# A change to a kernel

A Trainium2 kernel in Tile for eight cores. Each change is traced through the code before it is run; then its result is given, and at the end why.

## The inputs

From the reference program:

~~~python
kernel_name = 'mk_seq_preln_d1_jaxref_r8_f2b9a6'
_drawn_inputs = setup_float32
def setup_float32(seed: int=0):
    np.random.seed(seed)
    _w = jnp.asarray
    def _L0_attn_setup():
        import jax, jax.numpy as jnp
        import numpy as np
        D_MODEL = 256
        N_HEADS = 16
        N_KV = 4
        GROUP = N_HEADS // N_KV
        D_K = D_MODEL // N_HEADS
        D_V = D_MODEL // N_KV
        THETA = 10000.0
        Q_DIM = N_HEADS * D_K
        K_DIM = N_KV * D_K
        V_DIM = N_KV * D_V
        def _apply_rope(t, sin, cos):
            half = t.shape[-1] // 2
            x1, x2 = (t[..., :half], t[..., half:])
            rot = jnp.concatenate([-x2, x1], axis=-1)
            return t * cos + rot * sin
        key = jax.random.key(0)
        k1, k2, k3 = jax.random.split(key, 3)
        x = jax.random.normal(k1, (2, 256, D_MODEL), dtype=jnp.float32)
        W_attn = jax.random.normal(k2, (D_MODEL, Q_DIM + K_DIM + V_DIM), dtype=jnp.float32) * 0.02
        W_out = jax.random.normal(k3, (N_HEADS * D_V, D_MODEL), dtype=jnp.float32) * 0.02
        b_out = jnp.zeros((D_MODEL,), dtype=jnp.float32)
        return {'x': x, 'W_attn': W_attn, 'W_out': W_out, 'b_out': b_out}
    _L0_attn_in = _L0_attn_setup()
    def _L0_ffn_setup():
        import jax, jax.numpy as jnp
        import numpy as np
        EPS = 1e-08
        def _quantize(w):
            gamma = jnp.mean(jnp.abs(w))
            return jnp.clip(jnp.round(w / (gamma + EPS)), -1.0, 1.0)
        def _bitlinear(x, w):
            return jnp.matmul(x, _quantize(w).T)
        key = jax.random.key(0)
        k1, k2, k3, k4 = jax.random.split(key, 4)
        d, h = (256, 704)
        x = jax.random.normal(k1, (4, 256, d), dtype=jnp.float32)
        w1 = jax.random.normal(k2, (h, d), dtype=jnp.float32)
        w2 = jax.random.normal(k3, (h, d), dtype=jnp.float32)
        w3 = jax.random.normal(k4, (d, h), dtype=jnp.float32)
        return {'x': x, 'w1': w1, 'w2': w2, 'w3': w3}
    _L0_ffn_in = _L0_ffn_setup()
    _d = {'L0_attn_x': _L0_attn_in['x'], 'L0_attn_W_attn': _L0_attn_in['W_attn'], 'L0_attn_W_out': _L0_attn_in['W_out'], 'L0_attn_b_out': _L0_attn_in['b_out'], 'L0_ffn_w1': _L0_ffn_in['w1'], 'L0_ffn_w2': _L0_ffn_in['w2'], 'L0_ffn_w3': _L0_ffn_in['w3']}
    _x0 = _d['L0_attn_x']
    _d['L0_attn_x'] = jax.random.normal(jax.random.fold_in(jax.random.key(0), 1), (1, 2048, 256), dtype=_x0.dtype)
    del _x0
    return _d
def setup_float32(seed=0):
    import zlib
    import numpy as np
    out = dict(_drawn_inputs(seed))
    spreads = {'L0_attn_b_out': (0.0, 0.304)}
    factors = {'L0_attn_W_attn': 6.77, 'L0_attn_W_out': 7.555}
    for name, (base, spread) in spreads.items():
        noise = np.random.default_rng([zlib.crc32(name.encode()), seed]).standard_normal(out[name].shape)
        drawn = base * np.exp(spread * noise) if base else spread * noise
        out[name] = jnp.asarray(drawn.astype(out[name].dtype))
    for name, factor in factors.items():
        out[name] = (out[name] * factor).astype(out[name].dtype)
    return out
def setup_inputs():
    return {k: jnp.asarray(v).astype(jnp.bfloat16) for k, v in setup_float32(0).items()}
~~~

## The kernel

This version passes the check below. Parts that the changes do not touch are left out, as marked.

~~~python
from collections import deque
import numpy as np
import concourse.bass as bass
from concourse import mybir
F32 = mybir.dt.float32
BF16 = mybir.dt.bfloat16
F16 = mybir.dt.float16
ALU = mybir.AluOpType
ACTF = mybir.ActivationFunctionType
ENG = mybir.EngineType
D = 256
NH = 16
NG = 4
L = 2048
HID = 704
# ... lines 16 to 24 stand in the diff
        "L0_attn_x": (None, CORES, None),
        "L0_ffn_w1": (CORES, None),
        "L0_ffn_w2": (CORES, None),
        "L0_ffn_w3": (CORES, None),
    }
def _rope_table():
    inv = 1.0 / 10000.0 ** (np.arange(0, 16, 2, dtype=np.float32) / np.float32(16))
    fr = np.arange(L, dtype=np.float32)[:, None] * inv[None, :].astype(np.float32)
    s, c = np.sin(fr), np.cos(fr)
    return np.concatenate([c, c, -s, s], axis=1).astype(np.float32)
# ... lines 35 to 41 stand in the diff
    vf = cp.tile([128, 16, 4, 65], BF16, name="e_vf")
    identf = cp.tile([128, 128], F32, name="e_identf")
    xv = xall[:].rearrange("p r (t d) -> p (r t) d", t=2)
    rope_n = rope_d[:, :].rearrange("(n p) c -> p n c", p=128)
    out_n = out[0].rearrange("(n p) d -> p n d", p=128)
    nc.vector.tensor_copy(out=identf[:], in_=identh[:])
    nc.vector.memset(vf[:, :, :, 64:65], 1.0)
    def norm(src, name):
        st = ex.tile([128, 6], F32, name="e_st")
        mv = ex.tile([128, 2], F32, name="e_mv")
        ve = ex.tile([128, 1], F32, name="e_ve")
        rs = ex.tile([128, 1], F32, name="e_rs")
        xn = ex.tile([128, D], F16, name="e_xn")
        nc.vector.bn_stats(out=st[:], in_=src)
        nc.vector.bn_aggr(out=mv[:], in_=st[:])
        nc.vector.tensor_scalar(out=ve[:], in0=mv[:, 1:2], scalar1=1e-5, scalar2=None, op0=ALU.add)
        nc.gpsimd.tensor_tensor(out=rs[:], in0=ve[:], in1=nhalf[:], op=ALU.pow)
        nc.vector.tensor_scalar(
            out=xn[:], in0=src, scalar1=mv[:, 0:1], scalar2=rs[:], op0=ALU.subtract, op1=ALU.mult
        )
        p = psA.tile([128, 2, 128], F16, name="e_xT", tag="m")
        for k in range(2):
            nc.tensor.transpose(p[:, k], xn[:, k * 128 : (k + 1) * 128], identh[:])
        xT = ex.tile([128, 2, 128], F16, name="e_xTs")
        nc.vector.tensor_copy(out=xT[:], in_=p[:])
        return xT
    def load(n):
        x = ex.tile([128, D], BF16, name="e_x")
        nc.vector.tensor_copy(out=x[:], in_=xv[:, bass.ds(n, 1)].rearrange("p n d -> p (n d)"))
        rope = ex.tile([128, 32], F32, name="e_rope")
        nc.sync.dma_start(out=rope[:], in_=rope_n[:, bass.ds(n, 1)].rearrange("p n c -> p (n c)"))
        return x, rope
    def rotate(dst, src, rope):
        tmp = ex.tile([128, 4, 16], F32, name="e_tmp")
# ... lines 76 to 79 left out
        nc.vector.tensor_tensor(out=dst[:, :, 0:16], in0=src, in1=cosb, op=ALU.mult)
        nc.vector.tensor_tensor(out=tmp[:, :, 0:8], in0=src[:, :, 8:16], in1=s0, op=ALU.mult)
        nc.vector.tensor_tensor(out=tmp[:, :, 8:16], in0=src[:, :, 0:8], in1=s1, op=ALU.mult)
        nc.vector.tensor_tensor(out=dst[:, :, 0:16], in0=dst[:, :, 0:16], in1=tmp[:], op=ALU.add)
    with tc.For_i(0, 16, 1) as n:
        x, rope = load(n)
        xT = norm(x[:], "k")
        pk = psA.tile([128, 512], F32, name="e_pk", tag="acc0")
        for k in range(2):
            nc.tensor.matmul(pk[:, 0:320], xT[:, k], wa[:, k, 256:576], start=k == 0, stop=k == 1)
        kr = ex.tile([128, 4, 32], F32, name="e_kr")
        rotate(kr, pk[:, 0:64].rearrange("p (g d) -> p g d", d=16), rope)
        pt = psA.tile([128, 128], F32, name="e_kTp", tag="acc1")
        nc.tensor.transpose(pt[:], kr[:].rearrange("p g c -> p (g c)"), identf[:])
        nc.vector.tensor_copy(out=kT[:, bass.ds(n * 128, 128)], in_=pt[:])
        nc.vector.tensor_copy(
            out=vf[:, bass.ds(n, 1), :, 0:64].rearrange("p n g e -> p (n g) e"),
            in_=pk[:, 64:320].rearrange("p (g e) -> p g e", e=64),
        )
    with tc.For_i(0, 16, 1) as n:
        x, rope = load(n)
        xT = norm(x[:], "q")
        pq = psA.tile([128, 512], F32, name="e_pq", tag="acc0")
        for k in range(2):
            nc.tensor.matmul(pq[:, 0:256], xT[:, k], wa[:, k, 0:256], start=k == 0, stop=k == 1)
        qh = pq[:, 0:256].rearrange("p (g j d) -> p j g d", g=4, j=4)
        qT = ex.tile([128, 4, 128], F32, name="e_qT")
        for j in range(4):
            qr = ex.tile([128, 4, 32], F32, name="e_qr")
            rotate(qr, qh[:, j], rope)
            pt = psA.tile([128, 128], F32, name="e_qTp", tag="acc1")
            nc.tensor.transpose(pt[:], qr[:].rearrange("p g c -> p (g c)"), identf[:])
            nc.vector.tensor_copy(out=qT[:, j], in_=pt[:])
        ctx = ex.tile([128, NH, 64], BF16, name="e_ctx")
        for h in range(NH):
# ... lines 115 to 128 stand in the diff
            nc.vector.tensor_scalar(out=nm[:], in0=nm[:], scalar1=-0.25, scalar2=None, op0=ALU.mult)
            p = ex.tile([128, L], BF16, name="e_p")
# ... lines 131 to 137 stand in the diff
                )
            pT = ex.tile([128, 16, 128], BF16, name="e_pT")
            for b in range(2):
                pp = psA.tile([128, 8, 128], BF16, name="e_pTp", tag=f"acc{b}")
# ... lines 142 to 148 stand in the diff
            nc.vector.reciprocal(out=rl[:], in_=acc[:, 64:65])
            nc.vector.tensor_scalar(out=ctx[:, h], in0=acc[:, 0:64], scalar1=rl[:], scalar2=None, op0=ALU.mult)
        cp_ = psA.tile([128, 8, 128], BF16, name="e_cT", tag="m")
        for b in range(8):
# ... lines 153 to 159 stand in the diff
        nc.vector.tensor_tensor(out=y[:], in0=po[:, 0:256], in1=x[:], op=ALU.add)
        nc.vector.tensor_tensor(out=y[:], in0=y[:], in1=bo[:], op=ALU.add)
        yT = norm(y[:], "y")
        hid = ex.tile([128, HB, 128], F16, name="e_hid")
        for b in range(HB):
            pf = psA.tile([128, 2, 128], F32, name="e_pf", tag="acc0")
            for u, wq in enumerate((w1q, w2q)):
                for k in range(2):
                    nc.tensor.matmul(
                        pf[:, u], wq[:, k, b * 128 : b * 128 + 128], yT[:, k], start=k == 0, stop=k == 1
                    )
            th = ex.tile([128, 128], F32, name="e_th")
            nc.scalar.activation(out=th[:], in_=pf[:, 0], func=ACTF.Tanh, scale=0.5)
            nc.vector.scalar_tensor_tensor(
                out=hid[:, b], in0=th[:], scalar=1.0, in1=pf[:, 1], op0=ALU.add, op1=ALU.mult
            )
        p3 = psA.tile([128, 512], F32, name="e_p3", tag="acc1")
        for b in range(HB):
            nc.tensor.matmul(p3[:, 0:256], hid[:, b], w3q[:, b], start=b == 0, stop=b == HB - 1)
        o = ex.tile([128, D], BF16, name="e_o")
        nc.vector.scalar_tensor_tensor(
            out=o[:], in0=p3[:, 0:256], scalar=0.5, in1=y[:], op0=ALU.mult, op1=ALU.add
        )
        nc.sync.dma_start(out=out_n[:, bass.ds(n, 1)].rearrange("p n d -> p (n d)"), in_=o[:])
def kernel(tc, ins, outs):
# ... lines 185 to 189 left out
    rope_d = nc.inline_tensor(_rope_table(), name="rope_tab")
    id_d = nc.inline_tensor(np.eye(128, dtype=np.float16), name="ident_tab")
    pid_s = nc.sync.partition_id()
    pid_v = nc.vector.partition_id()
    slots = [None] + [nc.vector.snap((pid_v + i) % 8) for i in range(1, 8)]
    with (
        tc.sbuf_pool(name="const", bufs=1) as cp,
# ... lines 197 to 203 stand in the diff
        wa = cp.tile([128, 2, 576], BF16, name="wa")
        rope = cp.tile([128, 2, 32], F32, name="rope")
        ident = cp.tile([128, 128], BF16, name="ident")
        identh = cp.tile([128, 128], F16, name="identh")
        zero = cp.tile([128, 512], BF16, name="zero")
        wo = cp.tile([128, 8, D], BF16, name="wo")
        bo = cp.tile([128, D], BF16, name="bo")
# ... lines 211 to 213 left out
        w2s = cp.tile([88, D], BF16, name="w2s")
        w3s = cp.tile([32, HID], BF16, name="w3s")
        xb = cp.tile([128, 2, D], F32, name="xb")
        nhalf = cp.tile([128, 1], F32, name="nhalf")
# ... lines 218 to 230 stand in the diff
        okx = cp.tile([128, 2], F32, name="okx")
        fsend = cp.tile([128, 2], F32, name="fsend")
        frecv = cp.tile([128, 8, 2], F32, name="frecv")
        flag = cp.tile([128, 1], mybir.dt.int32, name="flag")
        own_p = {}
        wsend = cp.tile([128, 552], BF16, name="wsend")
        wrecv = cp.tile([128, 8, 552], BF16, name="wrecv")
        w1q = cp.tile([128, 2, HB * 128], BF16, name="w1q")
        w2q = cp.tile([128, 2, HB * 128], BF16, name="w2q")
        w3q = cp.tile([128, HB, D], BF16, name="w3q")
        cT = [cp.tile([128, 8, 128], BF16, name=f"cT{t}") for t in range(2)]
# ... lines 242 to 244 left out
        nc.scalar.dma_start(out=identh[:], in_=id_d[:, :])
        nc.sync.dma_start(out=x_sb[1][:], in_=x_d[128:256, :])
        nc.scalar.dma_start(out=wa[:], in_=wa_d[:, :].rearrange("(k p) n -> p k n", p=128))
        nc.sync.dma_start(
            out=rope[:],
            in_=rope_d[:, :].rearrange("(r t p) c -> p r t c", p=128, t=2)[:, bass.ds(pid_s, 1)].rearrange("p r t c -> p (r t) c"),
# ... lines 251 to 254 left out
        nc.sync.dma_start(out=bo[:], in_=bo_d[:].unsqueeze(0).to_broadcast([128, D]))
        nc.sync.dma_start(out=bo1[:], in_=bo_d[:].unsqueeze(0))
        nc.sync.dma_start(out=wo[:], in_=wo_d[:, :].rearrange("(b p) n -> p b n", p=128))
        rot = [[cp.tile([128, 640], F16, name=f"rot{t}{n}") for n in range(2)] for t in range(2)]
        cc_ctx = tc.collective(
            replica_groups=[list(range(8))],
            shared_outs=[recv[0][:], recv[1][:], wrecv[:], resr[0][:], resr[1][:], xall[:], frecv[:]],
            sems=10,
        )
        with cc_ctx as cc, tc.manual_schedule(engines={ENG.PE, ENG.Activation, ENG.DVE, ENG.Pool}):
            for n in range(2):
                nc.gpsimd.memset(rot[0][n][:].bitcast(F32), 0.0)
            for g in range(4):
                nc.gpsimd.memset(kz[0][g][:].bitcast(F32), 0.0)
            for g in range(4):
                nc.gpsimd.memset(kz[1][g][:].bitcast(F32), 0.0)
            nc.vector.memset(zero[:], 0.0)
            nc.vector.memset(nhalf[:], -0.5)
            nc.scalar.activation(out=wk.tile([128, 1], F32, name="warm")[:], in_=nhalf[:], func=ACTF.Exp)
            nc.vector.memset(onesf[:], 1.0)
            nc.vector.memset(ones1[:], 1.0)
            for t in range(2):
                nc.vector.memset(vc[t][:, :, :, 64:65], 1.0)
            def bcast(dst, src, k):
                inc = cc.remote_dma_broadcast_einops(
# ... lines 280 to 289 stand in the diff
                nc.gpsimd.tensor_tensor(out=dst[:], in0=ve[:], in1=nhalf[:], op=ALU.pow)
            def layernorm_stats(src):
                st = wk.tile([128, 6], F32, name="st")
                mv = wk.tile([128, 2], F32, name="mv")
                rs = wk.tile([128, 1], F32, name="rs")
                nc.vector.bn_stats(out=st[:], in_=src)
                nc.vector.bn_aggr(out=mv[:], in_=st[:])
# ... lines 297 to 307 stand in the diff
                for k in range(2):
                    wq = wa[:, k, 0:256].rearrange("p (g j d) -> p j g d", g=4, j=4)
                    pqq = pq[:, 0:256].rearrange("p (j g d) -> p j g d", g=4, j=4)
                    nc.tensor.matmul(pqq, xT[:, k], wq, start=k == 0, stop=False, skip_group_check=True)
                    nc.tensor.matmul(
                        pq[:, 256:320], xT[:, k], wa[:, k, 256:320], start=False, stop=k == 1, skip_group_check=True
# ... lines 314 to 320 stand in the diff
            def rope_part(t, pq, lo, hi, ops=(0, 1, 2)):
                n = hi - lo
                rs = rs_x[t]
                qv = pq[:, 16 * lo : 16 * hi].rearrange("p (h c) -> p h c", c=16)
# ... lines 325 to 331 left out
                    (t2v[:, :, 0:8], qv[:, :, 8:16], s0),
                    (t2v[:, :, 8:16], qv[:, :, 0:8], s1),
                )
                for o in ops:
# ... lines 336 to 342 stand in the diff
                for g in range(4):
                    pr = slice(32 * g, 32 * g + 32)
# ... lines 345 to 351 stand in the diff
                    halves = [one[:, 256 * u : 256 * u + 256] for u in range(2)]
                for j in range(4):
                    for n in range(2):
                        nc.tensor.matmul(
                            halves[j // 2][:, (j % 2) * 128 : (j % 2 + 1) * 128],
                            rot[t][n][:, 128 * j : 128 * j + 128],
                            identh[:],
# ... lines 359 to 361 left out
                if t == 0:
                    for u in range(2):
                        nc.scalar.copy(out=qT[0][:, 256 * u : 256 * u + 256], in_=halves[u])
                else:
# ... lines 366 to 389 stand in the diff
                    if n not in sel:
                        continue
                    nc.vector.tensor_reduce(
# ... lines 393 to 399 stand in the diff
                        nc.tensor.transpose(p[:, o : o + 88], w[:, k * 128 : (k + 1) * 128], ident[0:88, 0:88])
                for b in range(HB):
                    m = min(128, HID - b * 128)
                    o = 352 + b * 32
                    nc.tensor.transpose(p[0:m, o : o + 32], w3s[:, b * 128 : b * 128 + m], ident[0:32, 0:32])
# ... lines 405 to 407 left out
            def weights_quant():
                tot = wk.tile([128, 3], F32, name="tot")
                nc.vector.tensor_reduce(
                    out=tot[:],
                    in_=wrecv[:, :, 544:550].bitcast(F32).rearrange("p r c -> p c r"),
                    axis=mybir.AxisListType.X,
# ... lines 414 to 416 left out
                pg = psA.tile([128, 512], F32, name="pg", tag="m")
# ... lines 418 to 425 left out
                def quant(dst, src, n):
                    shape = [128] + list(src.shape[1:])
# ... lines 428 to 430 left out
                    for nm, sc, op in (("pos", th, ALU.is_gt), ("neg", nth, ALU.is_lt)):
                        buf = cp.tile([128, 8, 88], BF16, name=f"{nm}{nq[0]}")
                        v = buf[:].rearrange("p a b -> p (a b)")[:, 0:sz].rearrange("p (a b) -> p a b", b=shape[2])
                        nc.vector.tensor_scalar(out=v, in0=src, scalar1=sc[:, n : n + 1], scalar2=None, op0=op)
                        parts.append(v)
                    nc.gpsimd.tensor_tensor(out=dst, in0=parts[0], in1=parts[1], op=ALU.subtract)
                for n, dst in enumerate((w1q, w2q)):
                    for k in range(2):
                        o = n * 176 + k * 88
                        quant(dst[:, k, 0:HID].rearrange("p (r i) -> p r i", i=88), wrecv[:, :, o : o + 88], n)
                        yield
                for b in range(HB):
                    o = 352 + b * 32
# ... lines 444 to 485 stand in the diff
                        p[:, off + j * 128 : off + (j + 1) * 128],
                        vc[t][:, i, g, :],
                        start=first and j == 0,
                        stop=last,
                        skip_group_check=True,
# ... lines 491 to 500 stand in the diff
                    lo = wk.tile([128, 1], F32, name="oklo")
                    hi = wk.tile([128, 1], F32, name="okhi")
                    nc.gpsimd.tensor_scalar(out=lo[:], in0=rs_x[t][:], scalar1=1e-3, scalar2=None, op0=ALU.is_ge)
                    nc.gpsimd.tensor_scalar(out=hi[:], in0=rs_x[t][:], scalar1=315.9, scalar2=None, op0=ALU.is_le)
                    nc.gpsimd.tensor_tensor(out=okx[:, t : t + 1], in0=lo[:], in1=hi[:], op=ALU.mult)
                bcast(xall[:], xs[:].rearrange("p t d -> p (t d)"), 5)
# ... lines 507 to 516 left out
            def recv_flag():
                tot = wk.tile([128, 1], F32, name="ftot")
                nc.vector.tensor_reduce(
# ... lines 520 to 526 stand in the diff
                    out=flag[:], in0=pf[:, 0:1], scalar1=FLAG_OK - 0.5, scalar2=None, op0=ALU.is_lt
                )
            def group_ep(ph, g, tail=False):
                av = accs[ph, g][:, 0:260].rearrange("p (h e) -> p h e", e=65)
# ... lines 531 to 533 left out
                for u in range(2):
                    nc.vector.tensor_tensor(
                        out=ctx[u][:],
                        in0=av[:, 2 * u : 2 * u + 2, 0:64],
                        in1=rl[:, 2 * u : 2 * u + 2].unsqueeze(2).to_broadcast([128, 2, 64]),
                        op=ALU.mult,
# ... lines 540 to 550 stand in the diff
                if tail:
                    cts = [wk.tile([128, 128], BF16, name=f"cts{u}")[:] for u in range(2)]
                    nc.scalar.copy(out=cts[0], in_=pTs[0])
                    nc.vector.tensor_copy(out=cts[1], in_=pTs[1])
                    next(held[0])
                else:
                    nc.vector.tensor_copy(out=cT[ph][:, 2 * g : 2 * g + 2], in_=pT[:])
                if tail:
# ... lines 559 to 575 stand in the diff
                        yield 132
                        yield
                for u in range(2):
                    nc.tensor.matmul(
                        po_t[ph][:, 0:256],
                        lhs[u],
                        wo[:, 2 * g + u],
                        start=first and u == 0 and ph == 0,
                        stop=g == 3 and u == 1,
                        skip_group_check=True,
                    )
                    yield 132
                if g == 3 and ph == 0:
                    work.append(ffn(ph))
            def ffn(ph, tail=False):
                if tail:
                    y = po_t[ph][:, 0:256]
                else:
                    y_sb = wk.tile([128, D], F32, name="y")
                    y = y_sb[:]
                    nc.vector.tensor_tensor(out=y, in0=po_t[ph][:, 0:256], in1=xb[:, ph], op=ALU.add)
# ... lines 597 to 600 left out
                nc.vector.tensor_scalar(out=dg[:], in0=ident[:], scalar1=rs[:], scalar2=None, op0=ALU.mult)
                if tail:
                    y_sb = wk.tile([128, D], F32, name="y")
                    nc.scalar.copy(out=y_sb[:], in_=y)
# ... lines 605 to 616 stand in the diff
                    nc.tensor.matmul(py[:, k], yc[:, k * 128 : (k + 1) * 128], dg[:], start=True, stop=True)
                yT = wk.tile([128, 2, 128], F16, name="yTs")
                nc.vector.tensor_copy(out=yT[:], in_=py)
                yield 132
                yield
# ... lines 622 to 629 stand in the diff
                        for u in range(2):
                            b = 2 * pr + u
                            for k in range(2):
                                nc.tensor.matmul(
                                    pf[:, 2 * n + u], wq[:, k, b * 128 : b * 128 + 128], yT[:, k], start=k == 0, stop=k == 1
# ... lines 635 to 640 left out
                    elif pr == 2:
                        flag_steps = recv_flag()
                        next(flag_steps)
                    nc.scalar.activation(out=th[:], in_=pf[:, 0:2], func=ACTF.Tanh, scale=0.5)
                    nc.vector.scalar_tensor_tensor(
                        out=hid[:, 2 * pr : 2 * pr + 2], in0=th[:], scalar=1.0, in1=pf[:, 2:4], op0=ALU.add, op1=ALU.mult
                    )
                    yield
                held[ph] = ffn_out(ph, hid, y, flag_steps if tail else iter(()))
# ... lines 650 to 656 stand in the diff
                yield
                nc.vector.scalar_tensor_tensor(
                    out=res[ph][:], in0=p3[:, 0:256], scalar=0.5, in1=y, op0=ALU.mult, op1=ALU.add
# ... lines 660 to 662 left out
                dst = out[0].rearrange("(r t p) d -> p t r d", t=2, p=128)[:, ph]
                parts = ((0, 128, 3),) if ph == 0 else ((0, 32, 4), (32, 64, 7), (64, 96, 8), (96, 128, 9))
                for lo, hi, k in parts:
# ... lines 666 to 683 stand in the diff
                st = wk.tile([128, 6], F32, name="fst")
                mv = wk.tile([128, 2], F32, name="fmv")
                xc = wk.tile([128, D], F16, name="xc")
# ... lines 687 to 690 left out
                xcs.append(xc)
                if t == 0:
                    xT0 = front_T(0, xc)
# ... lines 694 to 721 stand in the diff
            bcast(recv[1][:], send[1][:], 1)
            weights_sums((0,))
            fill_qz(0)
            def after_q1():
                rot_q(1)
            def after_s3():
                weights_sums((1, 2))
                weights_send()
                own_v(0)
# ... lines 731 to 737 stand in the diff
                try:
                    return next(queue[0])
                except StopIteration:
# ... lines 741 to 785 stand in the diff
                advance(work)
            for _ in group_ep(1, 3, tail=True):
                pass
            for _ in ffn(1, tail=True):
                pass
# ... lines 791 to 797 stand in the diff
~~~

## The check

Each version is built for the chip and then run in the instruction-level simulator with its race detector on. The run must end, and the outputs must be finite and agree with the reference within bounds. A version can fail by a data race, a semaphore race, a deadlock, NaN or inf, wrong values, a read of memory that it has not written, or a refusal by the build. The simulator fills memory that was never written with NaN and refuses most reads of bytes that still belong to an earlier tile. Tile gives a tile its slot at its first write; tiles of one tag take their slots in the order in which the code first writes them, while other ready work may be reordered; a deadlock over slots is found when the kernel is built.

## Change 1, to the kernel above

~~~diff
--- before.py
+++ after.py
@@ -16,9 +16,8 @@
 NCORE = 8
 CORES = ("core_a", "core_b", "hbm")
 HB = 6
-GROUPS = [(ph, g) for ph in range(2) for g in (0, 2, 1, 3)]
-LEAD = 8
-SHIFTED = (4, 5, 6, 7)
+GROUPS = [(ph, g) for ph in range(2) for g in range(4)]
+CREDIT = 300
 FLAG_OK = 34.0 * 128 * NCORE
 def input_shard_spec():
     return {
@@ -35,7 +34,7 @@
 def _ap(view, offset, dims):
     return bass.AP(view.tensor, view.offset + offset, [list(view.ap[0])] + [list(d) for d in dims])
 def _exact_path(
-    tc, cp, ex, psS, psA, xall, wa, wo, bo, rope_d, ident, identh, nhalf, w1q, w2q, w3q, out
+    tc, cp, ex, psS3, psS2, psA, xall, wa, wo, bo, rope_d, ident, identh, nhalf, w1q, w2q, w3q, out
 ):
     nc = tc.nc
     kT = cp.tile([128, L], F32, name="e_kT")
@@ -115,14 +114,14 @@
             g, j = h // 4, h % 4
             pr = slice(32 * g, 32 * g + 16)
             mx = ex.tile([128, 2], F32, name="e_mx")
-            ss = [psS.tile([128, 2, 512], F32, name="S") for _ in range(2)]
+            ss = [psS3.tile([128, 3, 512], F32, name="S3")[:, 0:2], psS2.tile([128, 2, 512], F32, name="S2")[:]]
             for b in range(4):
                 nc.tensor.matmul(
                     ss[b // 2][:, b % 2], qT[pr, j], kT[pr, b * 512 : (b + 1) * 512], start=True, stop=True
                 )
             for b in range(2):
                 nc.vector.tensor_reduce(
-                    out=mx[:, b : b + 1], in_=ss[b][:].rearrange("p a c -> p (a c)"), axis=mybir.AxisListType.X, op=ALU.max
+                    out=mx[:, b : b + 1], in_=ss[b].rearrange("p a c -> p (a c)"), axis=mybir.AxisListType.X, op=ALU.max
                 )
             nm = ex.tile([128, 1], F32, name="e_nm")
             nc.vector.tensor_tensor(out=nm[:], in0=mx[:, 0:1], in1=mx[:, 1:2], op=ALU.max)
@@ -131,7 +130,7 @@
             for b in range(2):
                 nc.scalar.activation(
                     out=p[:, b * 1024 : (b + 1) * 1024],
-                    in_=ss[b][:].rearrange("p a c -> p (a c)"),
+                    in_=ss[b].rearrange("p a c -> p (a c)"),
                     func=ACTF.Exp,
                     scale=0.25,
                     bias=nm[:],
@@ -142,7 +141,7 @@
                 for u in range(8):
                     nc.tensor.transpose(pp[:, u], p[:, (8 * b + u) * 128 : (8 * b + u + 1) * 128], ident[:])
                 nc.vector.tensor_copy(out=pT[:, 8 * b : 8 * b + 8], in_=pp[:])
-            acc = psA.tile([128, 512], F32, name="e_acc", tag="acc2")
+            acc = psA.tile([128, 512], F32, name="e_acc", tag="m")
             for u in range(16):
                 nc.tensor.matmul(acc[:, 0:65], pT[:, u], vf[:, u, g, :], start=u == 0, stop=u == 15)
             rl = ex.tile([128, 1], F32, name="e_rl")
@@ -153,7 +152,7 @@
             nc.tensor.transpose(cp_[:, b], ctx[:, 2 * b : 2 * b + 2].rearrange("p h e -> p (h e)"), ident[:])
         cT = ex.tile([128, 8, 128], BF16, name="e_cTs")
         nc.vector.tensor_copy(out=cT[:], in_=cp_[:])
-        po = psA.tile([128, 512], F32, name="e_po", tag="acc2")
+        po = psA.tile([128, 512], F32, name="e_po", tag="acc1")
         for b in range(8):
             nc.tensor.matmul(po[:, 0:256], cT[:, b], wo[:, b], start=b == 0, stop=b == 7)
         y = ex.tile([128, D], F32, name="e_y")
@@ -197,7 +196,8 @@
         tc.sbuf_pool(name="pt", bufs=4) as ptp,
         tc.sbuf_pool(name="wk", bufs=2) as wk,
         tc.sbuf_pool(name="ex", bufs=1) as ex,
-        tc.psum_pool(name="psS", bufs=2) as psS,
+        tc.psum_pool(name="psS3", bufs=1) as psS3,
+        tc.psum_pool(name="psS2", bufs=1) as psS2,
         tc.psum_pool(name="psA", bufs=1) as psA,
     ):
         x_sb = [cp.tile([128, D], BF16, name=f"x_sb{t}") for t in range(2)]
@@ -218,13 +218,11 @@
         onesf = cp.tile([128, 128], F32, name="onesf")
         send = [cp.tile([128, 384], BF16, name=f"send{t}") for t in range(2)]
         recv = [cp.tile([128, 8, 384], BF16, name=f"recv{t}") for t in range(2)]
-        kc = [cp.tile([128, 8, 128], F16, name=f"kc{t}") for t in range(2)]
+        kc = cp.tile([128, 19, 128], F16, name="kc")
         vc = [cp.tile([128, 8, 4, 65], BF16, name=f"vc{t}") for t in range(2)]
-        qz = [[cp.tile([128, 512], F16, name=f"qz{t}{g}") for g in range(4)] for t in range(2)]
+        qz = [cp.tile([96, 4, 512], F16, name=f"qz{t}") for t in range(2)]
         qT = [cp.tile([128, 512], F16, name=f"qT{t}") for t in range(2)]
         kz = [[cp.tile([128, 128], F16, name=f"kz{t}{g}") for g in range(4)] for t in range(2)]
-        kcs = cp.tile([64, 8, 2, 128], F16, name="kcs")
-        qzs = cp.tile([64, 512], F16, name="qzs")
         xs = cp.tile([128, 2, D], BF16, name="xs")
         xall = cp.tile([128, 8, 2 * D], BF16, name="xall")
         rlall = cp.tile([128, 32], F32, name="rlall")
@@ -280,10 +278,13 @@
                     dst.bitcast(mybir.dt.uint16), src.bitcast(mybir.dt.uint16), remote_sem=cc.sems[k], repeat="R p f -> S p R f"
                 )
                 cc.wait_inc(cc.sems[k], inc, acquire=[dst])
-            def warm_pe(n):
-                w = psS.tile([128, 2, 512], F32, name="S")
+            def s_tile(k):
+                if k % 2 == 0:
+                    return psS3.tile([128, 3, 512], F32, name="S3")
+                return psS2.tile([128, 2, 512], F32, name="S2")
+            def warm_pe(n, w):
                 for _ in range(n):
-                    nc.tensor.matmul(w[:, 0], zero[:, 0:128], zero[:], start=True, stop=True, skip_group_check=True)
+                    nc.tensor.matmul(w, zero[:, 0:128], zero[:], start=True, stop=True, skip_group_check=True)
             def rstd(dst, mv):
                 ve = wk.tile([128, 1], F32, name="ve")
                 nc.vector.tensor_scalar(out=ve[:], in0=mv[:, 1:2], scalar1=1e-5, scalar2=None, op0=ALU.add)
@@ -297,11 +298,14 @@
                 rstd(rs, mv)
                 return mv, rs
             def front_T(t, xc):
-                p = psA.tile([128, 2, 128], F16, name="xT", tag=("m", "acc2")[t])
+                if t == 0:
+                    p = psA.tile([128, 2, 128], F16, name="xT", tag="m")[:]
+                else:
+                    p = frA[:, 2].bitcast(F16)[:, 0:256].rearrange("p (a b) -> p a b", b=128)
                 for k in range(2):
                     nc.tensor.transpose(p[:, k], xc[:, k * 128 : (k + 1) * 128], identh[:])
                 xT = wk.tile([128, 2, 128], F16, name="xTs")
-                (nc.vector.tensor_copy if t == 0 else nc.scalar.copy)(out=xT[:], in_=p[:])
+                (nc.vector.tensor_copy if t == 0 else nc.scalar.copy)(out=xT[:], in_=p)
                 return xT
             def front_q(t, xT):
                 pq = psA.tile([128, 512], F32, name="pq", tag="acc0")[:]
@@ -314,7 +318,7 @@
                     )
                 return pq
             def front_v(t, xT):
-                pv = psA.tile([128, 512], F32, name="pv", tag="acc1")[:]
+                pv = frA[:, 1] if t == 0 else psA.tile([128, 512], F32, name="pv", tag="acc1")[:]
                 for k in range(2):
                     nc.tensor.matmul(pv[:, 0:256], xT[:, k], wa[:, k, 320:576], start=k == 0, stop=k == 1)
                 return pv
@@ -336,7 +340,7 @@
                     dst, src, tab = table[o]
                     nc.vector.scalar_tensor_tensor(out=dst, in0=src, scalar=rs[:], in1=tab, op0=ALU.mult, op1=ALU.mult)
             def rot_k(t):
-                pk = psA.tile([128, 128], F32, name="pk", tag=("m", "acc2")[t])
+                pk = psA.tile([128, 128], F32, name="pk", tag=("m", "acc1")[t])
                 for n in range(2):
                     nc.tensor.matmul(pk[:], rot[t][n][:, 512:640], identh[:], start=n == 0, stop=n == 1)
                 nc.vector.tensor_copy(out=send[t][:, 0:128].bitcast(F16), in_=pk[:])
@@ -345,7 +349,7 @@
                     nc.vector.tensor_copy(out=kz[t][g][pr, :], in_=send[t][pr, 0:128].bitcast(F16))
             def rot_q(t):
                 if t == 0:
-                    big = psS.tile([128, 2, 512], F32, name="S")
+                    big = s_tile(1)
                     halves = [big[:, u, 0:256] for u in range(2)]
                 else:
                     one = psA.tile([128, 512], F32, name="pqt", tag="m")
@@ -366,24 +370,27 @@
                     nc.vector.tensor_copy(out=qT[1][:], in_=one[:])
             def fill_qz(t):
                 for g in range(4):
-                    pr = slice(32 * g, 32 * g + 32)
-                    nc.gpsimd.tensor_copy(out=qz[t][g][pr, :], in_=qT[t][pr, :])
+                    for q in range(3):
+                        nc.gpsimd.tensor_copy(out=qz[t][32 * q : 32 * q + 32, g], in_=qT[t][32 * g : 32 * g + 32, :])
             def own_v(t):
                 nc.vector.tensor_copy(
                     out=vc[t][:, 0, :, 0:64], in_=send[t][:, 128:384].rearrange("p (g e) -> p g e", e=64)
                 )
-            def compact():
+            def keys_in(g, ts=(0, 1)):
+                for t in ts:
+                    for i in range(1, 8):
+                        p = 14 * g + 7 * t + i - 1
+                        q = p % 3
+                        src = recv[t][32 * g : 32 * g + 32, bass.ds(slots[i], 1)].rearrange("p r f -> p (r f)")
+                        nc.vector.tensor_copy(
+                            out=kc[32 * q : 32 * q + 32, p // 3], in_=src[:, 0:128].bitcast(F16)
+                        )
+            def values_in(t):
                 for i in range(1, 8):
-                    for t in range(2):
-                        src = recv[t][:, bass.ds(slots[i], 1)].rearrange("p r f -> p (r f)")
-                        nc.vector.tensor_copy(out=kc[t][:, i], in_=src[:, 0:128].bitcast(F16))
-                        nc.vector.tensor_copy(
-                            out=vc[t][:, i, :, 0:64], in_=src[:, 128:384].rearrange("p (g e) -> p g e", e=64)
-                        )
-            def shift_side():
-                nc.gpsimd.tensor_copy(out=qzs[:], in_=qz[1][3][64:128, :])
-                for t in range(2):
-                    nc.gpsimd.tensor_copy(out=kcs[:, 4:8, t], in_=kc[t][64:128, 4:8])
+                    src = recv[t][:, bass.ds(slots[i], 1)].rearrange("p r f -> p (r f)")
+                    nc.vector.tensor_copy(
+                        out=vc[t][:, i, :, 0:64], in_=src[:, 128:384].rearrange("p (g e) -> p g e", e=64)
+                    )
             def weights_sums(sel):
                 sums = wsend[:, 544:550].bitcast(F32)
                 for n, (w, np_) in enumerate(((w1s, 88), (w2s, 88), (w3s, 32))):
@@ -393,7 +400,7 @@
                         out=sums[0:np_, n : n + 1], in_=w[:], axis=mybir.AxisListType.X, op=ALU.add, apply_absolute_value=True
                     )
             def weights_send():
-                p = psA.tile([128, 544], BF16, name="wT", tag="acc2")
+                p = psA.tile([128, 544], BF16, name="wT", tag="acc1")
                 for n, w in enumerate((w1s, w2s)):
                     for k in range(2):
                         o = n * 176 + k * 88
@@ -444,42 +451,37 @@
                     quant(w3q[:, b].rearrange("p (r i) -> p r i", i=32), wrecv[:, :, o : o + 32], 2)
                     if b % 2:
                         yield
-            def emit_S(item, split=False):
-                s = psS.tile([128, 2, 512], F32, name="S")
-                if item[0] == "own":
-                    _, ph, t, half = item
-                    w = 256 if split else 512
-                    for o in range(0, 512, w):
-                        for gg in range(2):
-                            nc.tensor.matmul(
-                                s[:, gg, o : o + w], kz[t][half + 2 * gg][:], qT[ph][:, o : o + w], start=True, stop=True
-                            )
-                else:
-                    sides = [h[1] // 2 for h in item[1]]
-                    if sides == [1, 1] and item[1][1][:2] == (1, 3) and item[1][1][3] in SHIFTED:
-                        for u, (ph, g, t, i) in enumerate(item[1]):
-                            if u == 0:
-                                nc.tensor.matmul(s[:, u], kc[t][64:128, i], qz[ph][g][64:128, :], start=True, stop=True)
-                            else:
-                                nc.tensor.matmul(s[:, u], kcs[:, i, t], qzs[:], start=True, stop=True)
-                        return s
-                    for u, (ph, g, t, i) in enumerate(item[1]):
-                        pr = slice(64 * sides[u], 64 * sides[u] + 64) if sides[0] != sides[1] else slice(0, 128)
-                        nc.tensor.matmul(s[:, u], kc[t][pr, i], qz[ph][g][pr, :], start=True, stop=True)
+            def emit_S(n, split=False):
+                s = s_tile(n)
+                for u, h in enumerate(items[n]):
+                    if h[0] == "own":
+                        _, ph, t, g = h
+                        w = 256 if split else 512
+                        for o in range(0, 512, w):
+                            nc.tensor.matmul(s[:, u, o : o + w], kz[t][g][:], qT[ph][:, o : o + w], start=True, stop=True)
+                    else:
+                        _, ph, g, t, i = h
+                        p = 14 * g + 7 * t + i - 1
+                        pr = slice(32 * (p % 3), 32 * (p % 3) + 32)
+                        nc.tensor.matmul(s[:, u], kc[pr, p // 3], qz[ph][pr, g], start=True, stop=True)
                 return s
-            def emit_exp(item, s):
-                if item[0] == "own":
-                    p = cp.tile([128, 1024], BF16, name="own_p%d%d%d" % item[1:])
-                    own_p[item[1:]] = p
-                else:
-                    p = ptp.tile([128, 1024], BF16, name="P")
-                nc.scalar.activation(out=p[:], in_=s[:].rearrange("p a b -> p (a b)"), func=ACTF.Exp, scale=0.25)
+            def emit_exp(n, s):
+                k = len(items[n])
+                if items[n][0][0] == "own":
+                    p = cp.tile([128, 512 * k], BF16, name=f"own_p{n}")
+                    for u, h in enumerate(items[n]):
+                        own_p[h[1:]] = p[:, 512 * u : 512 * u + 512]
+                else:
+                    p = ptp.tile([128, 1536], BF16, name="P")
+                nc.scalar.activation(
+                    out=p[:, 0 : 512 * k], in_=s[:, 0:k].rearrange("p a b -> p (a b)"), func=ACTF.Exp, scale=0.25
+                )
                 return p
             accs, own_done = {}, set()
             def pv4(ph, g, p, off, t, i, last=False):
                 first = (ph, g) not in accs
                 if first:
-                    accs[ph, g] = psA.tile([128, 512], F32, name="acc", tag=f"acc{GROUPS.index((ph, g)) % 3}")
+                    accs[ph, g] = psA.tile([128, 512], F32, name="acc", tag=f"acc{GROUPS.index((ph, g)) % 2}")
                 for j in range(4):
                     nc.tensor.matmul(
                         accs[ph, g][:, j * 65 : j * 65 + 65],
@@ -491,10 +493,10 @@
                     )
             def pv_own(ph, g):
                 for t in range(2):
-                    pv4(ph, g, own_p[ph, t, g % 2], (g // 2) * 512, t, 0)
+                    pv4(ph, g, own_p[ph, t, g], 0, t, 0)
                     yield 132
                 own_done.add((ph, g))
-            po_t, held = {}, {}
+            po_t, held, tails = {}, {}, []
             def send_x():
                 for t in range(2):
                     nc.gpsimd.tensor_copy(out=xs[:, t], in_=x_sb[t][:])
@@ -520,7 +522,7 @@
                     out=tot[:], in_=frecv[:].rearrange("p r c -> p (r c)"), axis=mybir.AxisListType.X, op=ALU.add
                 )
                 yield
-                pf = psA.tile([128, 512], F32, name="pflag", tag="acc0")
+                pf = tails[1][:, 0]
                 nc.tensor.matmul(pf[:, 0:1], onesf[:], tot[:], start=True, stop=True)
                 yield
                 nc.vector.tensor_scalar(
@@ -540,11 +542,11 @@
                     )
                 yield
                 if tail:
+                    tails.extend([s_tile(0), s_tile(1)])
                     next(held[0])
-                    big = psS.tile([128, 2, 512], F32, name="S")[:].rearrange("p a b -> p (a b)").bitcast(BF16)[:, 0:128]
-                    pTs = [big, psA.tile([128, 128], BF16, name="ctxT", tag="acc0")[:]]
-                else:
-                    pT = psA.tile([128, 2, 128], BF16, name="ctxT", tag=f"acc{GROUPS.index((ph, g)) % 3}")
+                    pTs = [tails[0][:, 1 + u].bitcast(BF16)[:, 0:128] for u in range(2)]
+                else:
+                    pT = psA.tile([128, 2, 128], BF16, name="ctxT", tag=f"acc{GROUPS.index((ph, g)) % 2}")
                     pTs = [pT[:, 0], pT[:, 1]]
                 for u in range(2):
                     nc.tensor.transpose(pTs[u], ctx[u][:].rearrange("p h e -> p (h e)"), ident[:])
@@ -559,17 +561,12 @@
                     yield from out_proj(ph, g, cts)
                 else:
                     yield 132
-                    lhs = {gg: [cT[ph][:, 2 * gg + u] for u in range(2)] for gg in (0, g)}
-                    if ph == 0:
-                        work.append(out_proj(ph, g, lhs[g]))
-                    else:
-                        for gg in {0: (), 2: (0, 2), 1: (1,)}[g]:
-                            urgent.append(out_proj(ph, gg, lhs[gg]))
+                    work.append(out_proj(ph, g, [cT[ph][:, 2 * g + u] for u in range(2)]))
             def out_proj(ph, g, lhs):
                 yield
                 first = g == 0
                 if first:
-                    po_t[ph] = psA.tile([128, 512], F32, name="po", tag=("m", "acc2")[ph])
+                    po_t[ph] = psA.tile([128, 512], F32, name="po", tag="m")
                     if ph == 1:
                         nc.tensor.matmul(po_t[ph][:, 0:256], ident[:], x_sb[ph][:], start=True, stop=False, skip_group_check=True)
                         nc.vector.tensor_tensor(out=po_t[ph][:, 0:256], in0=po_t[ph][:, 0:256], in1=bo[:], op=ALU.add)
@@ -605,12 +602,12 @@
                     y = y_sb[:]
                     next(held[0], None)
                     send_flag()
-                    warm_pe(4)
+                    warm_pe(4, tails[1][:, 0])
                 yield
                 yield
                 yield
                 if tail:
-                    py = psS.tile([128, 2, 512], F32, name="S")[:, 0].rearrange("p (a b) -> p a b", b=128)[:, 0:2]
+                    py = tails[1][:, 1].rearrange("p (a b) -> p a b", b=128)[:, 0:2]
                 else:
                     py = psA.tile([128, 2, 128], F32, name="yT", tag="m")[:]
                 for k in range(2):
@@ -622,8 +619,7 @@
                 hid = wk.tile([128, HB, 128], F16, name="hid")
                 for pr in range(3):
                     if tail and pr == 2:
-                        big = psS.tile([128, 2, 512], F32, name="S")
-                        pf = big[:, 0].rearrange("p (a b) -> p a b", b=128)
+                        pf = tails[0][:, 1].rearrange("p (a b) -> p a b", b=128)
                     else:
                         pf = psA.tile([128, 4, 128], F32, name="pf", tag=("acc0", "acc1")[pr] if tail else "m")[:]
                     for n, wq in enumerate((w1q, w2q)):
@@ -650,7 +646,7 @@
                 if tail:
                     yield from held[ph]
             def ffn_out(ph, hid, y, after):
-                p3 = psA.tile([128, 512], F32, name="p3", tag="m")[:]
+                p3 = tails[0][:, (0, 2)[ph]]
                 for b in range(HB):
                     nc.tensor.matmul(p3[:, 0:256], hid[:, b], w3q[:, b], start=b == 0, stop=b == HB - 1)
                 next(after, None)
@@ -666,18 +662,15 @@
                     bcast(resr[ph][lo:hi], res[ph][lo:hi], k)
                 for lo, hi, k in parts:
                     (nc.scalar if lo % 64 else nc.sync).dma_start(out=dst[lo:hi], in_=resr[ph][lo:hi])
-            items = [("own", ph, t, h) for ph in range(2) for t in range(2) for h in range(2)]
-            streams = [
-                [(ph, g, t, i) for ph in range(2) for g in side for i in range(1, 8) for t in range(2)]
-                for side in ((0, 1), (2, 3))
-            ]
-            order = streams[0][:LEAD]
-            for u, v in zip(streams[0][LEAD:], streams[1]):
-                order += [u, v]
-            order += streams[1][len(streams[0]) - LEAD :]
-            items += [("rem", order[2 * n : 2 * n + 2]) for n in range(len(order) // 2)]
+            halves = [("own", ph, t, g) for ph in range(2) for t in range(2) for g in range(4)]
+            halves += [("rem", ph, g, t, i) for ph, g in GROUPS for t in range(2) for i in range(1, 8)]
+            items, at = [], 0
+            for size in [1, 2] + [3, 2] * 25:
+                items.append(halves[at : at + size])
+                at += size
             ss, ps = {}, {}
-            warm_pe(6)
+            frA = s_tile(0)
+            warm_pe(6, frA[:, 0])
             rs_x = [cp.tile([128, 1], F32, name=f"frs{t}") for t in range(2)]
             xcs = []
             for t in range(2):
@@ -694,28 +687,25 @@
             nc.gpsimd.tensor_copy(out=ident[:], in_=identh[:])
             for n in range(2):
                 nc.gpsimd.memset(rot[1][n][:].bitcast(F32), 0.0)
-            for t in range(2):
-                for g in range(4):
-                    nc.gpsimd.memset(qz[t][g][:].bitcast(F32), 0.0)
             nc.gpsimd.memset(wsend[:].bitcast(F32), 0.0)
             for wq in (w1q, w2q):
                 nc.gpsimd.memset(wq[:, :, HID : HB * 128], 0.0)
-            warm_pe(1)
+            warm_pe(1, frA[:, 0])
             pq0 = front_q(0, xT0)
             xT1 = front_T(1, xcs[1])
             pv0 = front_v(0, xT0)
             rope_part(0, pq0, 0, 20)
             nc.scalar.activation(out=send[0][:, 128:384], in_=pv0[:, 0:256], func=ACTF.Copy, scale=rs_x[0][:])
-            warm_pe(2)
+            warm_pe(2, frA[:, 0])
             rot_k(0)
             rot_q(0)
             bcast(recv[0][:], send[0][:], 0)
             pq1 = front_q(1, xT1)
             pv1 = front_v(1, xT1)
             nc.scalar.activation(out=send[1][:, 128:384], in_=pv1[:, 0:256], func=ACTF.Copy, scale=rs_x[1][:])
-            ss[0] = emit_S(items[0], split=True)
+            ss[0] = emit_S(0, split=True)
             rope_part(1, pq1, 16, 20)
-            ss[1] = emit_S(items[1])
+            ss[1] = emit_S(1)
             rope_part(1, pq1, 0, 16, ops=(0,))
             rot_k(1)
             rope_part(1, pq1, 0, 16, ops=(1, 2))
@@ -731,7 +721,9 @@
                 own_v(1)
                 nc.gpsimd.tensor_tensor(out=xb[:, 0], in0=x_sb[0][:], in1=bo[:], op=ALU.add)
                 fill_qz(1)
-                compact()
+                for t in range(2):
+                    keys_in(0, (t,))
+                    values_in(t)
             work, urgent = deque(), deque()
             credit = [0]
             def advance(queue):
@@ -741,45 +733,48 @@
                     queue.popleft()
                     return 0
             def step():
-                credit[0] = min(credit[0] + 300, 400)
+                credit[0] = min(credit[0] + CREDIT, 400)
+                before = credit[0]
                 for queue in (urgent, work):
                     while queue and credit[0] > 0:
                         cost = advance(queue)
                         if cost is None:
                             break
                         credit[0] -= cost
+                return before - credit[0]
             for n, it in enumerate(items):
-                ps[n] = emit_exp(it, ss.pop(n))
+                ps[n] = emit_exp(n, ss.pop(n))
+                if n + 2 < len(items):
+                    ss[n + 2] = emit_S(n + 2)
                 if n == 1:
                     after_q1()
-                if n + 2 < len(items):
-                    ss[n + 2] = emit_S(items[n + 2])
-                if n == 1:
                     after_s3()
                 if n == 5:
                     urgent.append(pv_own(0, 0))
-                if n == 6:
-                    urgent.append(pv_own(0, 2))
+                if n in (6, 9, 12):
+                    keys_in((n - 3) // 3)
                 if n == 9:
                     send_x()
-                if n == 20:
-                    shift_side()
-                if n == 12:
+                if n == 10:
                     work.append(weights_quant())
-                if it[0] == "rem":
+                if it[0][0] == "rem":
                     p = ps.pop(n)
-                    for u, (ph, g, t, i) in enumerate(it[1]):
+                    for u, (_, ph, g, t, i) in enumerate(it):
                         while (ph, g) not in own_done:
                             advance(urgent)
                         end = (t, i) == (1, 7)
                         pv4(ph, g, p, u * 512, t, i, last=end)
                         k = GROUPS.index((ph, g))
-                        if (t, i) == (1, 6) and k < 6:
-                            urgent.append(pv_own(*GROUPS[k + 2]))
+                        if (t, i) == (1, 4) and k < 7:
+                            urgent.append(pv_own(*GROUPS[k + 1]))
                         if end and k < 7:
                             urgent.append(group_ep(ph, g))
                 if n >= 5:
-                    step()
+                    done = step()
+                    if it[0][0] == "rem" and done < 200 and n < len(items) - 2:
+                        nc.tensor.matmul(
+                            accs[ph, g][:, 260:512], zero[:, 0:128], zero[:, 0:252], start=False, stop=False, skip_group_check=True
+                        )
             while urgent:
                 advance(urgent)
             while work:
@@ -791,7 +786,7 @@
         unsafe = nc.values_load(flag[0:1, 0:1], min_val=0, max_val=1)
         with tc.If(unsafe != 0, preferred_fallthrough_block=False):
             env = dict(
-                cp=cp, ex=ex, psS=psS, psA=psA, xall=xall, wa=wa, wo=wo, bo=bo, rope_d=rope_d, ident=ident,
+                cp=cp, ex=ex, psS3=psS3, psS2=psS2, psA=psA, xall=xall, wa=wa, wo=wo, bo=bo, rope_d=rope_d, ident=ident,
                 identh=identh, nhalf=nhalf, w1q=w1q, w2q=w2q, w3q=w3q, out=out,
             )
             _exact_path(tc, **env)
~~~

### Trace

1. Hunks in order.
- Constants: `GROUPS` becomes plain order, `CREDIT = 300`; `LEAD` and `SHIFTED` go.
- `_exact_path`: scores come from `psS3`/`psS2`, `e_acc` moves to `m`, `e_po` to `acc1`.
- Pools: `psS` (2 x 2 banks) becomes `psS3` (3) and `psS2` (2).
- SBUF: `kc` is one [128,19,128], `qz` is two [96,4,512]; `kcs` and `qzs` go.
- Front: `s_tile`; `warm_pe` takes its target; `front_T(1)` and `front_v(0)` use `frA`; `rot_k(1)` and `wT` use `acc1`.
- `fill_qz`, `keys_in`, `values_in` replace the compaction and shift.
- `emit_S`/`emit_exp` take an item number; items hold 1, 2 or 3 halves.
- Accumulators use two tags; the tail uses `tails`; `po` always takes `m`; `p3` is in `tails[0]`.
- Main loop: reordered emission, new times, and a zero filler matmul.

2. PSUM total: 3 + 2 + tags `m`, `acc0`, `acc1` = 8 banks, the Trainium skill's figure per partition. Every printed `acc2` is replaced.

3. SBUF: `kc` 4864 B replaces 4096 plus `kcs` 4096; `qz` stays at 8192 and `qzs` loses 1024; `ptp` grows from 4 x 2048 to 4 x 3072. Net is -3328 - 1024 + 4096 = -256 B. Own probabilities stay at 16 x 1024 B.

4. Item counts. There are 16 own halves and 8 x 14 = 112 remote, 128 in all; sizes 1 + 2 + 25 x 5 = 128, giving 52 items. Cumulative counts are 1, 3, 6, 8, 11, 13, 16, so item 6 ends the own halves exactly and no item mixes kinds. Even items have at most 3 halves and use S3; odd items have 2 and use S2.

5. Are own operands ready? Item 2 holds (0,0,3), (0,1,0), (0,1,1) and is emitted at n=0; `rot_k(1)` has written `kz[1]` by then. Item 3 is still ph 0 and is emitted before `after_q1()`. Item 4 is the first with ph 1, emitted at n=2, after `rot_q(1)` wrote `qT[1]` at n=1. Closed.

6. Remote operands. `p = 14 * g + 7 * t + i - 1` reaches 55, and 55 // 3 = 18 fits 19 columns. Item 7 (p = 0, 1) is emitted at n=5; `keys_in(0, (t,))` runs at n=1. Group 1 begins at half 30, in item 12, emitted at n=10; its keys are written at n=6. Group 2 begins at half 44, item 18, emitted at n=16; keys at n=9. Group 3 begins at half 58, item 24, emitted at n=22; keys at n=12. `values_in` fills `vc` at n=1, before the first remote `pv4` at n=7.

7. `fill_qz` copies rows 32g..32g+31 of `qT` to rows 0, 32 and 64 of slot g, so all 96 rows are written without the removed memset. `kz` holds group g in those same 32 rows, so the contraction is complete with K=32. Both operands start at the same row, one of 0, 32, 64: legal row tiles. The copies have one input, so the Vector rule on two inputs in different quadrants does not arise.

8. Do different row tiles write one PSUM bank at once? The Trainium skill's PSUM page says software must prevent this. In an item of 3, the halves take distinct q and distinct banks `s[:, u]`. The same S tile is reused only after the exp of item n has read it. Closed.

9. Front lifetimes. `frA` bank 0 takes warm-up, bank 2 the fp16 transposes, bank 1 `pv0`. Its readers, the copy to `xT1` and the activation into `send[0]`, are emitted before `emit_S(0)` takes S3. `rot_q(0)`'s S2 tile is read by the two scalar copies before `emit_S(1)`. `pv1` in `acc1` is read before `rot_k(1)` takes `acc1`; `wT` follows. No wait points forward.

10. Accumulator tags. Group k+1 takes the tag of k-1. `pv_own` of k+1 is queued at (1,4) of group k, while `group_ep` of k-1 was queued earlier in the same FIFO `urgent`. So the ep's reads and `ctxT` come first. The own chunk always opens the bank, since the loop advances `urgent` until `own_done` holds.

11. Filler: `accs[ph, g][:, 260:512]` with `start=False`. The group's first matmul cleared the whole bank's written bits, so the first filler overwrites with zero and later ones add zero; only 0:260 is read. Could it write after `ctxT` has replaced that accumulator? If the group's end is an item's last half, `step()` may run one segment of `group_ep`, but its bare `yield` stands before `ctxT` and None breaks the queue loop. The next item's `(ph, g)` is the next group. The filler then follows the DVE reads of the same tile, which Tile orders. Closed.

12. Tag `m`: could `out_proj(1, 0)` take it before `ffn(0)` has read `po_t[0]`? `work` is FIFO, but `ffn(0)` is appended only when `out_proj(0, 3)` ends. Group (0,3) ends at half 71, item 29; (1,0) at half 85, item 34. The ep needs about two steps and `out_proj` about two more (2 x 132 against 300), so `ffn(0)` joins near n=32, ahead of n=35 or later. This holds if `weights_quant`, started at n=10, does not lag long: seven yields are printed, others may be in left-out lines. Three output projections at two or three steps each still end near n=28. Small residual risk of a deadlock.

13. Tail. `tails` are taken after items 50 and 51. `p3` of ph 0 is bank 0 of the S3 tile and is computed at `next(held[0])`, after `tails.extend`. The transposes use banks 1 and 2, copied to `cts` before `pf` at `pr == 2` reuses bank 1 and `p3` of ph 1 reuses bank 2. In the S2 tile, warm-up and later the flag use bank 0, `py` bank 1. `po_t[1]` keeps `m`, since `p3` left it; `pf` uses `acc0` and `acc1`, already read. All are AP slices with matching shapes.

14. `_exact_path`: `e_acc` in `m` is read into `ctx` before `e_cT` takes `m`; `e_po` in `acc1` is read into `y` before `e_p3`. `ss[b]` is an AP in both entries. The exp over 1536 contiguous fp32 is below the 4K PSUM limit.

15. Weighing: no certain fault was found. The riskiest new access is the filler write to a finishing accumulator, closed by the `yield` before `ctxT`; next is the `m` order, which rests on the step counts. The forecast is a pass.

Verdict before the run: it passes the check (chance of passing: 77 in 100).

### Result

The version passed the check.

## Why change 1 passed

A near version deadlocked:

~~~text
concourse.bass_interp.DeadlockException: Deadlock detected!
Tile pg_700 (needed by I-701, InstMatmult from kernel.py::425) is waiting for a slot of tag 'm' of pool 'psA' (bufs=1); all of that tag's slots are held by po_654.
If the tiles on a line above must be live at the same time, raise bufs= for their tag or give some of them another tag.
Core 0, ins I-705, InstMatmult from kernel.py::466 deadlocked waiting for instruction I-701, InstMatmult from kernel.py::425 to start in instruction I-705
Core 0, ins I-706, InstMatmult from kernel.py::466 deadlocked waiting for instruction I-705, InstMatmult from kernel.py::466 to start in instruction I-706
[cut]
~~~

From that version to this one:

~~~diff
--- before.py
+++ after.py
@@ -756,5 +756,5 @@
                 if n == 9:
                     send_x()
-                if n == 15:
+                if n == 10:
                     work.append(weights_quant())
                 if it[0][0] == "rem":
~~~

The weak place is tag `m` of `psA`, which has one slot. Both `weights_quant`, with `pg`, and `out_proj(0, 0)`, with `po`, allocate there. `po_t[0]` stays live until `ffn(0)` reads it, and `ffn(0)` is queued only when `out_proj(0, 3)` ends.

`work` is first in, first out. Group (0, 0) ends at half 29, in item 12, and only then is its `group_ep` queued, which later appends `out_proj(0, 0)`. With `if n == 10:`, `weights_quant` is already ahead, and `out_proj` cannot start before it finishes. So `pg` is used and freed before `po` takes `m`.

The near version differs only in `n == 15`. Its message names the pair: `pg_700` waits for the slot of `m` held by `po_654`. The matmul I-701 waits for that slot; I-705 and I-706 wait behind it in the order kept by `tc.manual_schedule`. `po` is freed only by later work, including PE matmuls of the remaining output projections, so the wait closes on itself.

The deciding rule comes from the code and the message: a tile of a one-slot tag must not be requested while that slot's holder can be released only by work ordered after the request.

On a chip. No chip run of this version is shown, and a pass in the simulator leaves that open.

The trace in hindsight. The forecast was right. The step that the cause turns on is step 12, the order of `m`, which step 15 ranked behind the filler; it weighed only `out_proj(1, 0)` against `ffn(0)` and treated `weights_quant` as a cause of delay. It did not see that `pg` itself takes `m`, so the pair in the near version's message was missed. Its counts hold: group (0,3) ends in item 29, (1,0) in item 34, and the printed loops of `weights_quant` yield seven times (four, then three). Its times for `ffn(0)` were estimates over left-out lines. The result settles the build-time deadlock it left as a "Small residual risk". The filler of step 11 also passed in the simulator.

To carry over. When work sharing a one-slot PSUM tag is queued at a new loop trip, list every generator that allocates that tag and check that each short-lived tile is requested either before the long-lived one, whose release needs later work on the same engine, or after the work that releases it.
